# Two-layer multi-head attention with routed experts, causal attention between layers

A Trainium2 kernel in raw Bass, and a series of changes to it. Each change is traced through the code, then its result is given.

The kernel runs two layers, each with layer-normalised projections, a 16-head attention, an output projection and a routed expert stage; a causal attention over 128 columns stands between the layers. Each engine has its own fully unrolled stream, and semaphore counts alone order the streams. In `stage_heads` the tensor engine sends score tiles, head transposes, output projections and row transposes through a ring of three PSUM banks, `RING_BANKS = (0, 1, 7)`, in an order that `ring_entries` computes once. `ring_full` counts the entries written and `ring_read` the entries that vector has read; scalar reads the few entries in `BY_ACT`. Rows are then scattered by expert into blocks of `x_dram`, and the sync engine loads each block's rows and its expert's weights by the index in `blocki`.

## The inputs

The reference program's inputs, by name, type and shape:

~~~text
L0_attn_x: float32 [4, 512, 128]
L0_attn_Wq: float32 [128, 128]
L0_attn_Wk: float32 [128, 128]
L0_attn_Wv: float32 [128, 128]
L0_ffn_ln1_g: float32 [128]
L0_ffn_ln1_b: float32 [128]
L0_ffn_ln2_g: float32 [128]
L0_ffn_ln2_b: float32 [128]
L0_ffn_wq: float32 [128, 128]
L0_ffn_bq: float32 [128]
L0_ffn_wk: float32 [128, 128]
L0_ffn_bk: float32 [128]
L0_ffn_wv: float32 [128, 128]
L0_ffn_bv: float32 [128]
L0_ffn_wo: float32 [128, 128]
L0_ffn_bo: float32 [128]
L0_ffn_gate_w: float32 [128, 8]
L0_ffn_gate_b: float32 [8]
L0_ffn_w1: float32 [8, 128, 512]
L0_ffn_b1: float32 [8, 512]
L0_ffn_w2: float32 [8, 512, 128]
L0_ffn_b2: float32 [8, 128]
~~~

## The kernel

This version passes the check below. Parts that the changes do not touch are left out, as marked.

~~~python
from contextlib import ExitStack
import numpy as np
import concourse.bass as bass
from concourse import mybir
F32 = mybir.dt.float32
BF16 = mybir.dt.bfloat16
I32 = mybir.dt.int32
U32 = mybir.dt.uint32
ALU = mybir.AluOpType
ACT = mybir.ActivationFunctionType
AX = mybir.AxisListType
P = 128
B, T = 4, 512
TT = T // P
NT = B * TT
NH, HD = 16, 8
E, F = 8, 512
FC = F // P
EPS = 1e-5
GROUP = 4
GROUPS = NH // GROUP
PARTS = 3
Q_PART = (0, 0, 0, 1, 1, 2)
K_PART = (0, 1, 2, 0, 1, 0)
RUNS = ((0, 3), (3, 2), (5, 1))
STACK = len(Q_PART) * HD
HALF = P // 2
PAIRS = GROUP // 2
UNITS = TT * PAIRS
LAYER_GROUPS = B * GROUPS
LAYER_UNITS = LAYER_GROUPS * UNITS
LEAD = 14
SLOTS = 2 * GROUPS
VW = HD + 1
TILES = NT + E - 1
COLS = TILES + TILES % 2
LDQK = 4
STORED = 2 * len(RUNS) * 16
_AT, _W = {}, 0
for _name, _n in (("ident", P), ("wq", P), ("wk", P), ("wv", P), ("wo", P), ("aq", P), ("ak", P), ("av", P),
                  ("bv", P), ("bo", P), ("causal", P), ("before", P), ("ones", P), ("gate_w", E), ("gate_b", E),
                  ("g1", 1), ("b1", 1), ("g2", 1), ("b2", 1), ("bq", 1), ("bk", 1), ("iota", E),
                  ("row", 1), ("dump", COLS), ("base", E),
                  ("upto", E * E), ("tops", E), ("tile", COLS), ("starts", COLS * E)):
    _AT[_name] = (_W, _W + _n)
    _W += _n
PARAMS = _W
DEEP = 6
SUMS = (2, 7, 2, 2)
THROUGH = 2
APART, ALONE = (6, 3, 4, 5), (7, 7, 7, 7)
ROW = P + 4
REGION = NT
BLOCKS = E * REGION + E - 1
CLEAR = BLOCKS * ROW // 12
ROUTED = ((0, 12), (12, NT))
EW = F + FC * P + FC + P
NEXT = {(2, 2): 0, (3, 2): 1, (4, 2): 2}
PREPARED = len(NEXT)
def stat_number(layer, rows, b):
    return (layer * 3 + ("x", "ffn", "attn").index(rows)) * B + b + 1
def prep_banks(layer, b):
    if layer == 0:
        return 2, 3, 4, 5
    return ALONE if b < THROUGH else APART
def uses(i):
    return len(range(i % DEEP, TILES, DEEP))
def filled_by(layer, j):
    return 16 * (layer * uses(j % DEEP) + j // DEEP + 1)
class Tally:
    def __init__(self, sem):
        self.sem, self.n = sem, 0
    def add(self, ins, by=1):
        ins.then_inc(self.sem, by)
        self.n += by
        return ins
    def now(self):
        return self.n
def ring_entries():
    order = {}
    def put(*key):
        order[key] = len(order)
    def maxima(e):
        for r in range(2):
            put("max", e, r)
    for e in range(LEAD):
        maxima(e)
        if e == UNITS + 2:
            put("mT", 0)
    for e in range(LAYER_UNITS):
        g, u = divmod(e, UNITS)
        if e + LEAD < LAYER_UNITS:
            maxima(e + LEAD)
        if u == MT_AT and g + 1 < LAYER_GROUPS:
            put("mT", g + 1)
        if u == HEADS_AT and g:
            put("oT", g - 1)
        if u == OUT_AT and g and g % GROUPS == 0:
            put("OT", g // GROUPS - 1)
        if u == WO_AT and g > 1 and g % GROUPS == 1:
            put("wo", g // GROUPS - 1)
        if e in ROWS_AT:
            put("uT", ROWS_AT.index(e))
        if e == LOGITS_AT:
            put("lg", 0)
        if e == RANKS_AT:
            put("rk", 0)
    put("oT", LAYER_GROUPS - 1)
    put("OT", B - 1)
    put("wo", B - 1)
    put("uT", B - 1)
    put("lg", 1)
    put("rk", 1)
    return order
FREE_AT = LAYER_UNITS - LEAD
ROWS_AT, LOGITS_AT, RANKS_AT = (FREE_AT + 2, FREE_AT + 3, FREE_AT + 4), FREE_AT + 7, FREE_AT + 11
MT_AT, HEADS_AT, OUT_AT, WO_AT = 4, 5, 7, 1
RING = ring_entries()
PER = len(RING)
RING_BANKS = (0, 1, 7)
ORDER = list(RING)
BY_ACT = {("OT", b) for b in range(B)} | {("mT", g) for g in range(LAYER_GROUPS)} | {("uT", B - 1)}
DVE_READ = {key: sum(o not in BY_ACT for o in ORDER[:r + 1]) for key, r in RING.items()}
DPER = PER - len(BY_ACT)
def program(nc, x, params, experts, out):
    with ExitStack() as ctx:
        def sb(name, shape, dt=F32):
            return ctx.enter_context(nc.sbuf_tensor(name, shape, dt))
        def sem(name):
            return ctx.enter_context(nc.semaphore(name))
        q_dram = nc.dram_tensor("q_stacks", (B, NH, STACK, T), BF16).ap()
        k_dram = nc.dram_tensor("k_stacks", (B, NH, STACK, T), BF16).ap()
        x_dram = nc.dram_tensor("expert_in", (BLOCKS * P, ROW), F32).ap()
        y_dram = nc.dram_tensor("expert_out", ((NT + COLS) * P, P), F32).ap()
        par = sb("par", [P, PARAMS])
        X = sb("X", [P, NT, P])
        U = sb("U", [P, NT, P])
        N = sb("N", [P, NT, ROW])
        Nb = sb("Nb", [P, 2, TT, P])
        Y = sb("Y", [P, NT, P])
# ... lines 141 to 152 left out
        M = sb("M", [P, 2, TT, GROUP])
# ... lines 154 to 156 left out
        MT = sb("MT", [PARTS * GROUP, 2, T], BF16)
# ... lines 158 to 160 left out
        O = sb("O", [P, TT, P])
        OT = sb("OT", [P, T])
# ... lines 163 to 175 left out
        L = sb("L", [P, NT, E])
# ... lines 177 to 197 left out
        W = [flat[:, i * EW:(i + 1) * EW] for i in range(DEEP)]
# ... lines 199 to 205 left out
        PS = ctx.enter_context(nc.psum_tensor("PS", [P, 8, T], F32))
        def pr(name, rows=P):
            a, b = _AT[name]
            return par[0:rows, a:b]
        S = {n: sem(n) for n in (
# ... lines 211 to 223 left out
        def link(eng, tally, ins):
            tally.add(ins)
            eng.wait_ge(tally.sem, tally.now())
        def ring_bank(key):
            return RING_BANKS[RING[key] % 3]
        def filled(layer, key):
            return layer * PER + RING[key] + 1
        def emptied(layer, key):
            return layer * DPER + DVE_READ[key]
        block = ctx.enter_context(nc.Block())
        @block.sync
        def _(sp):
            def load_x(b):
                sp.dma_start(X[:, b * TT:(b + 1) * TT, :],
                             x[b * T:(b + 1) * T, :].rearrange("(t p) d -> p t d", p=P)).then_inc(S[f"x_loaded{b}"], 16)
# ... lines 239 to 260 left out
            def load_block(j):
                return sp.value_load(blocki[0:1, j:j + 1], min_val=0, max_val=BLOCKS - 1)
            def load_weights(block, j):
                sp.dma_start(W[j % DEEP], experts[bass.ds(block // REGION, 1), :, :].rearrange("o p w -> p (o w)"))\
                    .then_inc(S[f"w_loaded{j % DEEP}"], 16)
            def load_rows(block, j):
                sp.dma_start(xt[:, j % DEEP, :], x_dram.rearrange("(n p) d -> n p d", p=P)[bass.ds(block, 1), :, :]
                             .rearrange("o p d -> p (o d)")).then_inc(S[f"xt_loaded{j % DEEP}"], 16)
            for layer in range(2):
# ... lines 270 to 288 left out
                for g in range(LAYER_GROUPS):
                    load_max(layer, g)
                    ahead = g + GROUPS + 1
                    if ahead < LAYER_GROUPS:
                        if ahead >= SLOTS:
                            sp.wait_ge(S["scores_full"], layer * LAYER_UNITS + (ahead - SLOTS + 1) * UNITS)
                        load_stacks(layer, ahead)
                sp.wait_ge(S["blocks_ready"], layer + 1)
                block = {}
                for j in range(DEEP):
                    block[j] = load_block(j)
                    load_weights(block[j], j)
                for j in range(DEEP, 2 * DEEP):
                    block[j] = load_block(j)
                sp.wait_ge(S["scattered"], 16 * NT * (layer + 1))
                for j in range(DEEP):
                    load_rows(block[j], j)
# ... lines 306 to 323 left out
        def _(pool):
# ... lines 325 to 331 left out
            link(pool, step, last)
            def inverse_deviations(layer, rows, b):
                t = slice(b * TT, (b + 1) * TT)
                pool.wait_ge(S["stat_done"], stat_number(layer, rows, b))
                link(pool, step, nc.gpsimd.tensor_scalar(rstd[:, t, 0], mv[:, t, 1], EPS, 1.0, ALU.add, ALU.mult))
                nc.gpsimd.tensor_tensor(rstd[:, t, 0], rstd[:, t, 0], nhalf[:, t], ALU.pow).then_inc(S["rstd_ready"], 1)
# ... lines 338 to 349 left out
            def split_max(layer, g):
                m = M[:, g % 2, :, :].rearrange("p c (r q) -> p (c r) q", q=PAIRS)
                part = Mp[:, g % 2, :, :, :, :].rearrange("p c r a q -> p (c r) a q")
                rest, none = (t[:, :, :].rearrange("p c (r q) -> p (c r) q", q=PAIRS) for t in (Mr, zero))
                pool.wait_ge(S["ring_read"], emptied(layer, ("max", (g + 1) * UNITS - 1, 1)))
                link(pool, step, nc.gpsimd.tensor_tensor(part[:, :, 0, :], m, none, ALU.add))
                link(pool, step, nc.gpsimd.tensor_tensor(rest, m, part[:, :, 0, :], ALU.subtract))
# ... lines 357 to 406 left out
                        attention_rows(b)
        @block.tensor
        def _(pe):
            ident = pr("ident")
            mm = nc.tensor.matmul
            pe.wait_ge(S["loaded"], 16)
            pe.wait_ge(S["setup_done"], 1)
            def turn_rows(layer, b):
                pe.wait_ge(S["rows_ready"], layer * B + b + 1)
                if layer and b == 0:
                    pe.wait_ge(S["a_o_read"], 2)
                elif layer and b < THROUGH:
                    pe.wait_ge(S["v_read"], layer * B + b)
                for c in range(TT):
                    last = nc.tensor.transpose(PS[:, prep_banks(layer, b)[0], c * P:(c + 1) * P], Nb[:, b % 2, c, :], ident)
                last.then_inc(S["hT_filled"], 1)
            def project_in(layer, b, j):
                n = layer * B + b
                if j == 0:
                    pe.wait_ge(S["hT_ready"], n + 1)
                if layer and b < THROUGH:
                    pe.wait_ge(S["rests_ready"], 2 * n + j)
                elif n and j == 0:
                    pe.wait_ge(S["rests_ready"], 2 * n)
                mm(PS[:, prep_banks(layer, b)[1 + j], :], pr(("wq", "wk")[j]), hT[:, b % 2, :], start=True, stop=True)\
                    .then_inc(S["qkv_filled"], 1)
            def project_v(layer, b):
                n = layer * B + b
                if layer and b < THROUGH:
                    pe.wait_ge(S["rests_ready"], 2 * n + 2)
                elif n:
                    pe.wait_ge(S["v_read"], n)
                for c in range(TT):
                    last = mm(PS[:, prep_banks(layer, b)[3], c * P:(c + 1) * P], hT[:, b % 2, c * P:(c + 1) * P], pr("wv"),
                              start=True, stop=True)
                last.then_inc(S["qkv_filled"], 1)
            def stage_prep(layer):
                if layer:
                    project_in(layer, 1, 0)
                    project_in(layer, 1, 1)
                    project_v(layer, 1)
                for b in range(2 * layer, B - 1):
                    turn_rows(layer, b)
                    project_in(layer, b, 0)
                    project_in(layer, b, 1)
                    project_v(layer, b)
                    if layer == 0 and b == 0:
                        pe.wait_ge(S["gates_ready"], 1)
                        mm(PS[:, 7, 0:E], pr("ones"), gateW[:, :], start=True, stop=True)
                        mm(PS[:, 7, E:2 * E], xT[0][:, :], pr("gate_w"), start=True, stop=True).then_inc(S["gates_full"], 1)
            def stage_heads(layer):
                def free_bank(key):
# ... lines 459 to 464 left out
                    if before[0] == "mT":
                        pe.wait_ge(S["maxT_ready"], layer * LAYER_GROUPS + before[1] + 1)
                    elif before[0] == "OT":
                        pe.wait_ge(S["OT_ready"], layer * B + before[1] + 1)
                    elif before == ("uT", B - 1):
                        pe.wait_ge(S["hT2_ready"], layer + 1)
                    else:
# ... lines 472 to 492 left out
                def scores(e):
# ... lines 494 to 496 left out
                    if u == 0:
                        pe.wait_ge(S[f"max_loaded{g % 2}"], 16 * 2 * (layer * LAYER_GROUPS // 2 + g // 2 + 1))
                    pe.wait_ge(S["exp_done"], layer * LAYER_UNITS + e + 1)
                    for r in range(2):
                        rows = slice(r * HALF, r * HALF + STACK + PARTS)
# ... lines 502 to 504 left out
                def values(g, kc, half):
                    b, q = g // GROUPS, slice(half * (T // 2), (half + 1) * (T // 2))
                    if half == 0:
                        pe.wait_ge(S["exp_done"], layer * LAYER_UNITS + g * UNITS + PAIRS * (kc + 1) + 2)
                        if kc == 0:
                            pe.wait_ge(S["o_read"], layer * LAYER_GROUPS + g)
                    for j in range(GROUP):
                        p, r = divmod(j, 2)
                        h = g % GROUPS * GROUP + j
                        v0 = (kc * NH + h) * VW
                        last = mm(PS[32 * j:32 * j + VW, 6, q], Vall[:, b, v0:v0 + VW], Pb[:, PAIRS * kc + p, r, q],
                                  start=(kc == 0 and half == 0), stop=(kc == TT - 1), skip_group_check=True)
                    if half:
                        last.then_inc(S["pv_done"], 1)
# ... lines 519 to 524 left out
                def outputs_T(b):
                    s = free_bank(("OT", b))
                    pe.wait_ge(S["ring_read"], emptied(layer, ("oT", GROUPS * (b + 1) - 1)))
                    for c in range(TT):
                        last = nc.tensor.transpose(PS[:, s, c * P:(c + 1) * P], O[:, c, :], ident)
                    last.then_inc(S["ring_full"], 1)
                def project(b):
                    s = free_bank(("wo", b))
                    pe.wait_ge(S["OT_ready"], layer * B + b + 1)
                    for c in range(TT):
                        last = mm(PS[:, s, c * P:(c + 1) * P], OT[:, c * P:(c + 1) * P], pr("wo"), start=True, stop=True)
                    last.then_inc(S["ring_full"], 1)
                def rows_T(b):
                    s = free_bank(("uT", b))
                    pe.wait_ge(S["ring_read"], emptied(layer, ("wo", b)))
                    for c in range(TT):
                        last = nc.tensor.transpose(PS[:, s, c * P:(c + 1) * P], U[:, b * TT + c, :], ident)
                    last.then_inc(S["ring_full"], 1)
# ... lines 543 to 570 left out
                else:
                    pe.wait_ge(S["a_v_read"], B)
                    pe.wait_ge(S["a_o_read"], B)
                for e in range(LEAD):
                    maxima(e)
                    if e == 1:
                        turn_rows(layer, B - 1)
                    if e == 2:
                        project_in(layer, B - 1, 0)
                        project_in(layer, B - 1, 1)
                    if e == 3:
                        project_v(layer, B - 1)
                    if e == UNITS + 2:
                        max_columns(0)
# ... lines 585 to 588 left out
                for e in range(LAYER_UNITS):
                    g, u = divmod(e, UNITS)
                    scores(e)
                    if e + LEAD < LAYER_UNITS:
                        maxima(e + LEAD)
                    if g and u == 0:
                        values(g - 1, 2, 1)
                    if g and u == 1:
                        values(g - 1, 3, 0)
                    if u == WO_AT and g > 1 and g % GROUPS == 1:
                        project(g // GROUPS - 1)
                    if g and u == 2:
                        values(g - 1, 3, 1)
                    if u == MT_AT and g + 1 < LAYER_GROUPS:
                        max_columns(g + 1)
                    if u == 4:
                        values(g, 0, 0)
                    if u == 5:
                        values(g, 0, 1)
                        values(g, 1, 0)
                    if u == HEADS_AT and g:
                        head_rows(g - 1)
                    if u == 6:
                        values(g, 1, 1)
                    if u == 7:
                        values(g, 2, 0)
                    if u == OUT_AT and g and g % GROUPS == 0:
                        outputs_T(g // GROUPS - 1)
                    if e in ROWS_AT:
                        rows_T(ROWS_AT.index(e))
                    if e == LOGITS_AT:
                        logits(0)
                    if e == RANKS_AT:
                        ranks(0)
                values(LAYER_GROUPS - 1, 2, 1)
                values(LAYER_GROUPS - 1, 3, 0)
# ... lines 625 to 663 left out
            def stage_attention():
                def front(b, c):
                    hb = hT[:, b % 2, :]
                    if c == 0:
                        pe.wait_ge(S["a_rows"], b + 1)
                        if b:
                            pe.wait_ge(S["a_qk_read"], 2 * b)
                        for t in range(TT):
                            last = nc.tensor.transpose(PS[:, 0, t * P:(t + 1) * P], Nb[:, b % 2, t, :], ident)
                        last.then_inc(S["a_hT_filled"], 1)
                    elif c == 1:
                        pe.wait_ge(S["a_hT_ready"], b + 1)
                        if b:
                            pe.wait_ge(S["a_v_read"], b)
                        mm(PS[:, 1, :], pr("aq"), hb, start=True, stop=True).then_inc(S["a_qkv_full"], 1)
                    elif c == 2:
                        mm(PS[:, 0, :], pr("ak"), hb, start=True, stop=True).then_inc(S["a_qkv_full"], 1)
                    else:
                        pe.wait_ge(S["a_qk_read"], 2 * b + 1)
                        for t in range(TT):
                            last = mm(PS[:, 1, t * P:(t + 1) * P], hb[:, t * P:(t + 1) * P], pr("av"), start=True, stop=True)
                        last.then_inc(S["a_qkv_full"], 1)
                def scores(b, c):
# ... lines 687 to 689 left out
                    if n >= 2:
                        pe.wait_ge(S["a_exp"], n - 1)
                    mm(PS[:, 3 + c % 2, 0:w], AT_q[b % 2][:, c * P:w], AT_k[b % 2][:, 0:w], start=True, stop=False,
                       skip_group_check=True)
# ... lines 694 to 700 left out
                def turn(b, c):
                    pe.wait_ge(S["a_exp"], b * TT + c + 1)
                    if b * TT + c >= 2:
                        turned_read((b * TT + c - 2) // TT, (c - 2) % TT)
# ... lines 705 to 707 left out
                def sums(b, c):
                    turned_read(b, c)
                    if c == 0:
                        pe.wait_ge(S["a_v_read"], b + 1)
                        if b >= 2:
                            pe.wait_ge(S["a_o_read"], (0, 0, 1, 3)[b])
                    for kc in range(c + 1):
                        last = mm(PS[:, SUMS[b], c * P:(c + 1) * P], AT_pT[c % 2][:, kc * P:(kc + 1) * P],
                                  N[:, b * TT + kc, 0:P], start=(kc == 0), stop=(kc == c))
                    if c == TT - 1:
                        last.then_inc(S["a_o_full"], 1)
                for c in range(TT):
                    front(0, c)
                for s in range(B + 1):
                    for c in range(TT):
                        if s < B:
                            scores(s, c)
                        if s:
                            turn(s - 1, c)
                        if s < B - 1:
                            front(s + 1, c)
                        if s and c:
                            sums(s - 1, c - 1)
                        elif s >= 2:
                            sums(s - 2, TT - 1)
                        if (s, c) == (3, 2):
                            turn_rows(1, 0)
                        if (s, c) == (4, 0):
                            project_in(1, 0, 0)
                        if (s, c) == (4, 1):
                            project_in(1, 0, 1)
                        if (s, c) == (4, 2):
                            project_v(1, 0)
                        if (s, c) == (4, 3):
                            turn_rows(1, 1)
                sums(B - 1, TT - 1)
            for layer in range(2):
                stage_prep(layer)
                stage_heads(layer)
                stage_experts(layer)
                if layer == 0:
                    stage_attention()
        @block.scalar
        def _(act):
# ... lines 752 to 754 left out
            act.wait_ge(S["setup_done"], 1)
            def rows(layer, b):
                act.wait_ge(S["rstd_ready"], stat_number(layer, "x", b))
                if b >= 2:
                    act.wait_ge(S["hT_filled"], layer * B + b - 1)
                elif layer:
                    act.wait_ge(S["a_hT_filled"], B)
                for c in range(TT):
                    t = b * TT + c
                    last = activation(Nb[:, b % 2, c, :], X[:, t, :], ACT.Identity, bias=shift[:, t:t + 1], scale=twice[:, t, :])
                last.then_inc(S["rows_ready"], 1)
            def turned(layer, b):
                act.wait_ge(S["hT_filled"], layer * B + b + 1)
                activation(hT[:, b % 2, :], PS[:, prep_banks(layer, b)[0], :], ACT.Identity, bias=pr("b1"), scale=pr("g1"))\
                    .then_inc(S["hT_ready"], 1)
            def firsts(layer, b, j):
                n = layer * B + b
                if n >= 2 and j == 0:
                    act.wait_ge(S[f"parts_stored{b % 2}"], n // 2 * STORED)
                act.wait_ge(S["qkv_filled"], 3 * n + 1 + j)
                activation(parts[:, b % 2, j, 0, :], PS[:, prep_banks(layer, b)[1 + j], :], ACT.Identity, bias=pr(("bq", "bk")[j]))\
                    .then_inc(S["firsts_ready"], 1)
            def mids(layer, b):
                for j in range(2):
                    act.wait_ge(S["rests_ready"], 2 * (layer * B + b) + j + 1)
                    activation(parts[:, b % 2, j, 1, :], rest[:, b % 2, j, :], ACT.Copy).then_inc(S["mids_ready"], 1)
            def stage_prep(layer):
                if layer == 0:
                    rows(0, 0)
                    turned(0, 0)
                    rows(0, 1)
                    firsts(0, 0, 0)
                    firsts(0, 0, 1)
                    turned(0, 1)
                    mids(0, 0)
                    rows(0, 2)
                    firsts(0, 1, 0)
                    firsts(0, 1, 1)
                else:
                    firsts(1, 1, 0)
                    firsts(1, 1, 1)
                    rows(1, 2)
                turned(layer, 2)
                mids(layer, 1)
                rows(layer, 3)
                firsts(layer, 2, 0)
                firsts(layer, 2, 1)
                turned(layer, 3)
                mids(layer, 2)
                firsts(layer, 3, 0)
                firsts(layer, 3, 1)
                mids(layer, 3)
            def stage_heads(layer):
                def turned_max(g):
                    act.wait_ge(S["ring_full"], filled(layer, ("mT", g)))
                    activation(MT[:, g % 2, :], PS[0:PARTS * GROUP, ring_bank(("mT", g)), :].bitcast(BF16)[:, 0:T],
                               ACT.Copy).then_inc(S["maxT_ready"], 1)
                def take_heads(g):
                    act.wait_ge(S["pv_done"], 2 + (layer * LAYER_GROUPS + g + 1) * TT)
                    activation(oS[:, g % 2, :], PS[:, 6, :], ACT.Copy).then_inc(S["o_read"], 1)
                def outputs_T(b):
                    act.wait_ge(S["ring_full"], filled(layer, ("OT", b)))
                    activation(OT[:, :], PS[:, ring_bank(("OT", b)), :], ACT.Copy).then_inc(S["OT_ready"], 1)
                turned_max(0)
                for e in range(LAYER_UNITS):
                    g, u = divmod(e, UNITS)
                    act.wait_ge(S["scores_full"], layer * LAYER_UNITS + e + 1)
                    if g and u % PAIRS == 0:
                        act.wait_ge(S["pv_done"], 2 + (layer * LAYER_GROUPS + g - 1) * TT + u // PAIRS + 1)
                    activation(Pb[:, u, :, :], PS[:, 2 + 2 * (u % 2):4 + 2 * (u % 2), :], ACT.Exp,
                               scale=float(HD) ** -0.5).then_inc(S["exp_done"], 1)
                    if layer == 0 and u == 0 and 0 < g <= 12:
                        if g == 1:
                            act.wait_ge(S["y_zero"], 1)
                        act.dma_start(x_rows[:, (g - 1) * CLEAR:g * CLEAR], Y[:, :, :].rearrange("p t d -> p (t d)")[:, 0:CLEAR])\
                            .then_inc(S["cleared"], 16)
                    if u == 2 and g:
                        take_heads(g - 1)
                    if u == MT_AT and g + 1 < LAYER_GROUPS:
                        turned_max(g + 1)
                    if u == OUT_AT and g and g % GROUPS == 0:
                        outputs_T(g // GROUPS - 1)
                take_heads(LAYER_GROUPS - 1)
                outputs_T(B - 1)
                act.wait_ge(S["ring_full"], filled(layer, ("uT", B - 1)))
                activation(hT2[:, B - 1, :], PS[:, ring_bank(("uT", B - 1)), :], ACT.Copy).then_inc(S["hT2_ready"], 1)
            def stage_experts(layer):
                for j in range(TILES):
                    act.wait_ge(S["mid_full"], layer * TILES + j + 1)
                    for c in range(FC):
# ... lines 845 to 847 left out
            def stage_attention():
                def front(b, c):
                    if c == 0:
                        act.wait_ge(S["a_hT_filled"], b + 1)
                        activation(hT[:, b % 2, :], PS[:, 0, :], ACT.Copy).then_inc(S["a_hT_ready"], 1)
                        return
                    act.wait_ge(S["a_qkv_full"], b * 3 + c)
                    if c == 1:
                        activation(AT_q[b % 2], PS[:, 1, :], ACT.Copy, scale=float(P) ** -0.5).then_inc(S["a_qk_read"], 1)
                    elif c == 2:
                        activation(AT_k[b % 2], PS[:, 0, :], ACT.Copy).then_inc(S["a_qk_read"], 1)
                    else:
                        activation(N[:, b * TT:(b + 1) * TT, 0:P], PS[:, 1, :].rearrange("p (t d) -> p t d", d=P), ACT.Copy).then_inc(S["a_v_read"], 1)
                for c in range(TT):
                    front(0, c)
                for s in range(B + 1):
                    for c in range(TT):
                        if s < B:
                            w = (c + 1) * P
                            act.wait_ge(S["a_max"], s * TT + c + 1)
                            activation(AT_p[s % 2][:, c, 0:w], PS[:, 3 + c % 2, 0:w], ACT.Exp, bias=amx[:, s % 2, c:c + 1],
                                       accum_out=asum[:, s, c:c + 1]).then_inc(S["a_exp"], 1)
                        if s and c == TT - 1:
                            act.wait_ge(S["a_pT_full"], (s - 1) * TT + c + 1)
                            activation(AT_pT[c % 2], PS[:, 5 + c % 2, :], ACT.Copy).then_inc(S["a_pT3_read"], 1)
                        if s < B - 1:
                            front(s + 1, c)
                        if (s, c) == (2, 3):
                            rows(1, 0)
                        if (s, c) == (3, 3):
                            turned(1, 0)
                            rows(1, 1)
                        if (s, c) == (4, 0):
                            firsts(1, 0, 0)
                        if (s, c) == (4, 1):
                            firsts(1, 0, 1)
                        if (s, c) == (4, 2):
                            mids(1, 0)
                        if (s, c) == (4, 3):
                            turned(1, 1)
            for layer in range(2):
                stage_prep(layer)
                stage_heads(layer)
                stage_experts(layer)
                if layer == 0:
                    stage_attention()
        @block.vector
        def _(dve):
            v = nc.vector
# ... lines 897 to 900 left out
            def setup():
# ... lines 902 to 911 left out
                for name, n in (("pv_done", 2), ("exp_done", 2), ("y_ready", 2), ("setup_done", 1)):
                    dve.sem_inc(S[name], n)
            def statistics(layer, rows, b, src):
                for t in range(b * TT, (b + 1) * TT):
                    step.add(v.bn_stats(stats[:, t, :], src[:, t, :]))
# ... lines 917 to 919 left out
                last.then_inc(S["stat_done"], 1)
            def normalise(layer, rows, b, dst, src):
                dve.wait_ge(S["rstd_ready"], stat_number(layer, rows, b))
                for c in range(TT):
                    t = b * TT + c
                    last = v.tensor_scalar(dst[:, c, :], src[:, t, :], mv[:, t, 0:1], rstd[:, t, :], ALU.subtract, ALU.mult)
                return last
            def prep_statistics(layer, b):
                if layer == 0:
                    dve.wait_ge(S[f"x_loaded{b}"], 16)
                statistics(layer, "x", b, X)
            def rests(layer, b, j):
                n = layer * B + b
                dve.wait_ge(S["firsts_ready"], 2 * n + j + 1)
                v.scalar_tensor_tensor(rest[:, b % 2, j, :], PS[:, prep_banks(layer, b)[1 + j], :], pr(("bq", "bk")[j]),
                                       parts[:, b % 2, j, 0, :], ALU.add, ALU.subtract).then_inc(S["rests_ready"], 1)
            def take_values(layer, b):
                n = layer * B + b
                dve.wait_ge(S["qkv_filled"], 3 * n + 3)
                Vb = Vall[:, b, :].rearrange("p (c h w) -> p c h w", h=NH, w=VW)
                v.tensor_tensor(Vb[:, :, :, 0:HD], PS[:, prep_banks(layer, b)[3], :].rearrange("p (c h d) -> p c h d", c=TT, d=HD),
                                pr("bv").rearrange("p (h d) -> p h d", d=HD).unsqueeze(1).to_broadcast([P, TT, NH, HD]),
                                ALU.add).then_inc(S["v_read"], 1)
            def thirds(layer, b):
                n = layer * B + b
                dve.wait_ge(S["mids_ready"], 2 * n + 1)
                v.tensor_tensor(parts[:, b % 2, 0, 2, :], rest[:, b % 2, 0, :], parts[:, b % 2, 0, 1, :],
                                ALU.subtract).then_inc(S["q_parts"], 1)
# ... lines 948 to 951 left out
            def stage_heads(layer):
# ... lines 953 to 968 left out
                def row_max(e):
                    g, u = divmod(e, UNITS)
                    p, c = divmod(u, TT)
                    for r in range(2):
                        j = r * PAIRS + p
                        dve.wait_ge(S["ring_full"], filled(layer, ("max", e, r)))
                        v.tensor_reduce(M[:, g % 2, c, j:j + 1], PS[:, ring_bank(("max", e, r)), :], AX.X, ALU.max, negate=True)\
                            .then_inc(S["ring_read"], 1)
                def normalise_heads(g):
                    dve.wait_ge(S["ring_full"], filled(layer, ("oT", g)))
                    bank = PS[:, ring_bank(("oT", g)), :].rearrange("p (c j w) -> p c j w", c=TT, j=GROUP)
                    if g:
                        dve.wait_ge(S["ring_read"], emptied(layer, ("oT", g - 1)))
                    link(dve, step, v.reciprocal(rden[:, :, :, :], bank[:, :, :, HD:HD + 1]))
                    h0 = (g % GROUPS) * GROUP * HD
                    v.tensor_tensor(O[:, :, h0:h0 + GROUP * HD].rearrange("p c (j d) -> p c j d", d=HD),
                                    bank[:, :, :, 0:HD], rden[:, :, :, :].to_broadcast([P, TT, GROUP, HD]),
                                    ALU.mult).then_inc(S["ring_read"], 1)
                def project(b):
                    dve.wait_ge(S["u_biased"], layer * B + b + 1)
                    dve.wait_ge(S["ring_full"], filled(layer, ("wo", b)))
                    Ub = U[:, b * TT:(b + 1) * TT, :].rearrange("p c d -> p (c d)")
                    v.tensor_tensor(Ub, PS[:, ring_bank(("wo", b)), :], Ub, ALU.add).then_inc(S["ring_read"], 1)
                def take_rows(b):
                    dve.wait_ge(S["ring_full"], filled(layer, ("uT", b)))
                    v.tensor_copy(hT2[:, b, :], PS[:, ring_bank(("uT", b)), :]).then_inc(S["ring_read"], 1)
                def rows(b):
                    normalise(layer, "ffn", b, N[:, b * TT:(b + 1) * TT, 0:P], U).then_inc(S["n_ready"], 1)
                def means(part):
# ... lines 998 to 1028 left out
                def tile_table():
# ... lines 1030 to 1034 left out
                    link(dve, step, v.tensor_copy(nt[:, :], nti[:, :]))
                    link(dve, step, v.tensor_tensor(lowers[:, :, :], nt[:, :].unsqueeze(1).to_broadcast([P, E, E]),
                                                    pr("upto").rearrange("p (a b) -> p a b", b=E), ALU.mult))
                    step.add(v.tensor_reduce(ends[:, :], lowers[:, :, :], AX.X, ALU.add))
                    link(dve, step, v.tensor_tensor(skip[:, :], pr("tops"), nt[:, :], ALU.subtract))
                    link(dve, step, v.tensor_tensor(passed[:, :, :], pr("starts").rearrange("p (j e) -> p j e", e=E),
                                                    ends[:, :].unsqueeze(1).to_broadcast(spread), ALU.is_ge))
                    link(dve, step, v.tensor_tensor(jumps[:, :, :], passed[:, :, :], skip[:, :].unsqueeze(1).to_broadcast(spread), ALU.mult))
                    link(dve, step, v.tensor_reduce(blockf[:, :], jumps[:, :, :], AX.X, ALU.add))
                    v.tensor_tensor(blocki[:, :], blockf[:, :], pr("tile"), ALU.add).then_inc(S["blocks_ready"], 1)
                    step.add(v.tensor_tensor(blockf[:, :], blockf[:, :], pr("tile"), ALU.add))
                    link(dve, step, v.tensor_tensor(step_up[:, :], limit[:, 1:E + 1], limit[:, 0:E], ALU.subtract))
                    link(dve, step, v.tensor_tensor(jumps[:, :, :], passed[:, :, :], step_up[:, :].unsqueeze(1).to_broadcast(spread), ALU.mult))
                    link(dve, step, v.tensor_reduce(lastf[:, :], jumps[:, :, :], AX.X, ALU.add))
                    link(dve, step, v.scalar_tensor_tensor(lastf[:, :], blockf[:, :], float(P), lastf[:, :], ALU.mult, ALU.subtract))
                    link(dve, step, v.tensor_scalar(lastf[:, :], lastf[:, :], pr("row"), limit[:, 0:1], ALU.add, ALU.subtract))
                    link(dve, step, v.scalar_tensor_tensor(dump[:, :], lastf[:, :], 0.0, pr("dump"), ALU.is_ge, ALU.mult))
                for e in range(LEAD):
                    row_max(e)
                    if e == 1:
                        thirds(layer, 2)
                    if e == 2:
                        prepare(layer, 3)
                    if e == 3:
                        thirds(layer, 3)
                for e in range(LAYER_UNITS):
                    g, u = divmod(e, UNITS)
                    if e + LEAD < LAYER_UNITS:
                        row_max(e + LEAD)
                    if u == HEADS_AT and g:
                        normalise_heads(g - 1)
                    if u == WO_AT and g > 1 and g % GROUPS == 1:
                        project(g // GROUPS - 1)
                    if e == FREE_AT:
                        for b in range(B - 1):
                            dve.wait_ge(S["ring_read"], emptied(layer, ("wo", b)))
                            statistics(layer, "ffn", b, U)
                    if e in ROWS_AT:
                        take_rows(ROWS_AT.index(e))
                    if e == ROWS_AT[-1]:
                        means(0)
                        rows(0)
                    if e == LOGITS_AT:
                        choose(0)
                        rows(1)
                        rows(2)
                    if e == RANKS_AT:
                        place(0)
# ... lines 1083 to 1091 left out
            def stage_experts(layer):
                done = layer * TILES
                for b in range(B):
                    t = slice(b * TT, (b + 1) * TT)
                    add_half(X[:, t, :], U[:, t, :])
                def turned(j):
                    dve.wait_ge(S["xt_full"], done + j + 1)
                    step.add(v.tensor_tensor(tok_out[:, j:j + 1], xt[:, j % DEEP, P:P + 1], dump[:, j:j + 1], ALU.max))
                    v.tensor_scalar(xT[j % 2][:, :], PS[:, j % 2, 0:P], pr("g2"), pr("b2"), ALU.mult, ALU.add).then_inc(S["xT_ready"], 1)
# ... lines 1101 to 1112 left out
            def add_half(dst, src):
                return v.scalar_tensor_tensor(dst.rearrange("p t d -> p (t d)"), src.rearrange("p t d -> p (t d)"), 0.5,
                                              dst.rearrange("p t d -> p (t d)"), ALU.mult, ALU.add)
# ... lines 1116 to 1119 left out
            def stage_attention():
# ... lines 1121 to 1124 left out
                def maxima(b, c):
                    w = (c + 1) * P
                    dve.wait_ge(S["a_s_full"], b * TT + c + 1)
                    bank = PS[:, 3 + c % 2, :]
                    v.tensor_reduce(amx[:, b % 2, c:c + 1], bank[:, 0:w], AX.X, ALU.max, negate=True).then_inc(S["a_max"], 1)
                def turned(b, c):
                    w = (c + 1) * P
                    dve.wait_ge(S["a_pT_full"], b * TT + c + 1)
                    v.tensor_copy(AT_pT[c % 2][:, 0:w], PS[:, 5 + c % 2, 0:w]).then_inc(S["a_pT_read"], 1)
                def add_up(b):
                    dve.wait_ge(S["a_o_full"], b + 1)
                    t = slice(b * TT, (b + 1) * TT)
                    link(dve, step, v.reciprocal(arec[:, :, 0], asum[:, b, :]))
                    v.tensor_tensor(tmp[:, :, :], PS[:, SUMS[b], :].rearrange("p (c d) -> p c d", d=P),
                                    arec[:, :, :].to_broadcast([P, TT, P]), ALU.mult).then_inc(S["a_o_read"], 1)
                    dve.wait_ge(S["a_o_read"], b + 1)
                    link(dve, step, v.tensor_tensor(X[:, t, :], X[:, t, :], tmp[:, :, :], ALU.add))
                for b in range(B):
                    updated(b)
                for s in range(B + 1):
                    for c in range(TT):
                        if s < B:
                            maxima(s, c)
                        if s and c < TT - 1:
                            turned(s - 1, c)
                        if c == 1 and s >= 2:
                            add_up(s - 2)
                        if (s, c) in NEXT:
                            prep_statistics(1, NEXT[s, c])
                        if (s, c) == (4, 0):
                            rests(1, 0, 0)
                        if (s, c) == (4, 1):
                            rests(1, 0, 1)
                        if (s, c) == (4, 2):
                            take_values(1, 0)
                        if (s, c) == (4, 3):
                            thirds(1, 0)
                add_up(B - 1)
            for layer in range(2):
                stage_heads(layer)
                stage_experts(layer)
                if layer == 0:
                    stage_attention()
            for b in range(B):
                finish_ffn(1, b)
def kernel(**inputs):
# ... lines 1171 to 1208 left out
    aps = [nc.dram_tensor(n, v.shape, F32, kind="ExternalInput").ap() for n, v in arrays.items()]
    out = nc.dram_tensor("out", (B * T, P), F32, kind="ExternalOutput").ap()
# ... lines 1211 to 1214 left out
~~~

## The check

Each version is built for the chip and then run in the instruction-level simulator with its race detector on. The run must end, and the outputs must be finite and agree with the reference within bounds. A version can fail by a data race (a PSUM bank conflict among them), a semaphore race, a deadlock, NaN or inf, wrong values, a read of memory that it has not written, or a refusal by the build. The simulator fills memory that was never written with NaN and refuses most reads of bytes that still belong to an earlier tile.

## Change 1, to the kernel above

~~~diff
--- before.py
+++ after.py
@@ -413,9 +413,7 @@
             pe.wait_ge(S["setup_done"], 1)
             def turn_rows(layer, b):
                 pe.wait_ge(S["rows_ready"], layer * B + b + 1)
-                if layer and b == 0:
-                    pe.wait_ge(S["a_o_read"], 2)
-                elif layer and b < THROUGH:
+                if layer and 0 < b < THROUGH:
                     pe.wait_ge(S["v_read"], layer * B + b)
                 for c in range(TT):
                     last = nc.tensor.transpose(PS[:, prep_banks(layer, b)[0], c * P:(c + 1) * P], Nb[:, b % 2, c, :], ident)
@@ -442,8 +440,7 @@
                 last.then_inc(S["qkv_filled"], 1)
             def stage_prep(layer):
                 if layer:
-                    project_in(layer, 1, 0)
-                    project_in(layer, 1, 1)
+                    pe.wait_ge(S["a_exp"], B * TT)
                     project_v(layer, 1)
                 for b in range(2 * layer, B - 1):
                     turn_rows(layer, b)
@@ -730,16 +727,20 @@
                             sums(s - 1, c - 1)
                         elif s >= 2:
                             sums(s - 2, TT - 1)
+                        if (s, c) == (3, 1):
+                            turn_rows(1, 0)
                         if (s, c) == (3, 2):
-                            turn_rows(1, 0)
+                            project_in(1, 0, 0)
+                        if (s, c) == (3, 3):
+                            project_in(1, 0, 1)
                         if (s, c) == (4, 0):
-                            project_in(1, 0, 0)
+                            project_v(1, 0)
                         if (s, c) == (4, 1):
-                            project_in(1, 0, 1)
+                            turn_rows(1, 1)
                         if (s, c) == (4, 2):
-                            project_v(1, 0)
+                            project_in(1, 1, 0)
                         if (s, c) == (4, 3):
-                            turn_rows(1, 1)
+                            project_in(1, 1, 1)
                 sums(B - 1, TT - 1)
             for layer in range(2):
                 stage_prep(layer)
@@ -790,10 +791,6 @@
                     rows(0, 2)
                     firsts(0, 1, 0)
                     firsts(0, 1, 1)
-                else:
-                    firsts(1, 1, 0)
-                    firsts(1, 1, 1)
-                    rows(1, 2)
                 turned(layer, 2)
                 mids(layer, 1)
                 rows(layer, 3)
@@ -874,17 +871,22 @@
                             front(s + 1, c)
                         if (s, c) == (2, 3):
                             rows(1, 0)
+                        if (s, c) == (3, 1):
+                            turned(1, 0)
+                        if (s, c) == (3, 2):
+                            firsts(1, 0, 0)
+                            rows(1, 1)
                         if (s, c) == (3, 3):
-                            turned(1, 0)
-                            rows(1, 1)
+                            firsts(1, 0, 1)
                         if (s, c) == (4, 0):
-                            firsts(1, 0, 0)
+                            mids(1, 0)
                         if (s, c) == (4, 1):
-                            firsts(1, 0, 1)
+                            turned(1, 1)
+                            rows(1, 2)
                         if (s, c) == (4, 2):
-                            mids(1, 0)
+                            firsts(1, 1, 0)
                         if (s, c) == (4, 3):
-                            turned(1, 1)
+                            firsts(1, 1, 1)
             for layer in range(2):
                 stage_prep(layer)
                 stage_heads(layer)
@@ -1151,13 +1153,12 @@
                             add_up(s - 2)
                         if (s, c) in NEXT:
                             prep_statistics(1, NEXT[s, c])
+                        if (s, c) == (3, 2):
+                            rests(1, 0, 0)
+                        if (s, c) == (3, 3):
+                            rests(1, 0, 1)
                         if (s, c) == (4, 0):
-                            rests(1, 0, 0)
-                        if (s, c) == (4, 1):
-                            rests(1, 0, 1)
-                        if (s, c) == (4, 2):
                             take_values(1, 0)
-                        if (s, c) == (4, 3):
                             thirds(1, 0)
                 add_up(B - 1)
             for layer in range(2):
~~~

The change moves layer 1's preparation of batches 0 and 1 earlier into the attention stage on three engines, and removes the `a_o_read` wait from `turn_rows`. Two things are to be checked: whether `add_up(1)` has read `PS` bank 7 before `turn_rows(1, 0)` writes it, and whether the `rests_ready` count awaited by `project_in(1, 1, 1)` is reachable before `sums(B - 1, TT - 1)` is issued.

`SUMS = (2, 7, 2, 2)` puts `sums(1, c)` in `PS` bank 7, and `prep_banks(1, 0)` returns `ALONE`, bank 7 as well. PE issues `sums(1, 3)` at (3, 0) and `turn_rows(1, 0)` at (3, 1); vector reads the sums in `add_up(1)` at its own (3, 1). The transposes wait only for `rows_ready` at 5, which scalar's `rows(1, 0)` gives at (2, 3). `scores(3, 1)` asks for 12 `a_exp`, also scalar's (2, 3), and `sums(2, 0)` asks for one `a_o_read`, which `add_up(0)` supplies. No wait asks for the second, so PE can write bank 7 while `add_up(1)` has yet to read it. The Trainium skill's PSUM page calls the two at once a collision; the sums can also be lost.

`project_in(1, 1, 1)` waits for `rests_ready` at 2 * 5 + 1 = 11. Vector's attention steps supply numbers 9 and 10, then end in `add_up(B - 1)`, which needs `sums(B - 1, TT - 1)`, queued behind that wait. This circle is a second fault, but (3, 1) comes before (4, 3).

Verdict: it fails with a data race.

Result: the version failed with a data race.

~~~text
PsumBankConflict: PSUM bank conflict (core 0): DVE READ(PS) and the earlier PE WRITE(PS) both use PSUM bank 7, partitions 0-31, and nothing orders them: the earlier instruction is PE instruction #1612 and engine DVE is only synchronized with PE instructions through #1607. Two engines may not access one 2048-byte PSUM bank within the same 32-partition quadrant at the same time, reads included and whether or not their bytes overlap (here partitions 0-127 on PE and 0-127 on DVE): the bank is one single-ported RAM per partition and the hardware does not arbitrate. On trn2 the NEFF runs to completion and NRT reports TRAINIUM_NC_ERROR_TYPE_PSUM_COLLISION (NRT_EXEC_COMPLETED_WITH_ERR, code 1004), a colliding read can return corrupted data and a colliding Activation or DVE write is mostly dropped; measured for every pairing of a PE write, an Activation read or write and a DVE read or write in one block, clean across quadrants and across banks. Order the two with a semaphore wait, or put them on different banks. (neuron-cc's scheduler fences such pairs, in a pass concourse does not run; Tile serializes the accesses to each PSUM bank.)
[cut]
~~~

## Change 2, to the kernel above

~~~diff
--- before.py
+++ after.py
@@ -50,7 +50,7 @@
 THROUGH = 2
 APART, ALONE = (6, 3, 4, 5), (7, 7, 7, 7)
 ROW = P + 4
-REGION = NT
+REGION = 16
 BLOCKS = E * REGION + E - 1
 CLEAR = BLOCKS * ROW // 12
 ROUTED = ((0, 12), (12, NT))
@@ -95,9 +95,9 @@
             put("mT", g + 1)
         if u == HEADS_AT and g:
             put("oT", g - 1)
-        if u == OUT_AT and g and g % GROUPS == 0:
+        if u == OUT_AT and g > 1 and g % GROUPS == 1:
             put("OT", g // GROUPS - 1)
-        if u == WO_AT and g > 1 and g % GROUPS == 1:
+        if u == WO_AT and g > 2 and g % GROUPS == 2:
             put("wo", g // GROUPS - 1)
         if e in ROWS_AT:
             put("uT", ROWS_AT.index(e))
@@ -112,9 +112,9 @@
     put("lg", 1)
     put("rk", 1)
     return order
-FREE_AT = LAYER_UNITS - LEAD
+FREE_AT = LAYER_UNITS - LEAD + 1
 ROWS_AT, LOGITS_AT, RANKS_AT = (FREE_AT + 2, FREE_AT + 3, FREE_AT + 4), FREE_AT + 7, FREE_AT + 11
-MT_AT, HEADS_AT, OUT_AT, WO_AT = 4, 5, 7, 1
+MT_AT, HEADS_AT, OUT_AT, WO_AT = 4, 6, 3, 3
 RING = ring_entries()
 PER = len(RING)
 RING_BANKS = (0, 1, 7)
@@ -595,7 +595,7 @@
                         values(g - 1, 2, 1)
                     if g and u == 1:
                         values(g - 1, 3, 0)
-                    if u == WO_AT and g > 1 and g % GROUPS == 1:
+                    if u == WO_AT and g > 2 and g % GROUPS == 2:
                         project(g // GROUPS - 1)
                     if g and u == 2:
                         values(g - 1, 3, 1)
@@ -612,7 +612,7 @@
                         values(g, 1, 1)
                     if u == 7:
                         values(g, 2, 0)
-                    if u == OUT_AT and g and g % GROUPS == 0:
+                    if u == OUT_AT and g > 1 and g % GROUPS == 1:
                         outputs_T(g // GROUPS - 1)
                     if e in ROWS_AT:
                         rows_T(ROWS_AT.index(e))
@@ -832,7 +832,7 @@
                         take_heads(g - 1)
                     if u == MT_AT and g + 1 < LAYER_GROUPS:
                         turned_max(g + 1)
-                    if u == OUT_AT and g and g % GROUPS == 0:
+                    if u == OUT_AT and g > 1 and g % GROUPS == 1:
                         outputs_T(g // GROUPS - 1)
                 take_heads(LAYER_GROUPS - 1)
                 outputs_T(B - 1)
@@ -1041,8 +1041,8 @@
                                                     ends[:, :].unsqueeze(1).to_broadcast(spread), ALU.is_ge))
                     link(dve, step, v.tensor_tensor(jumps[:, :, :], passed[:, :, :], skip[:, :].unsqueeze(1).to_broadcast(spread), ALU.mult))
                     link(dve, step, v.tensor_reduce(blockf[:, :], jumps[:, :, :], AX.X, ALU.add))
-                    v.tensor_tensor(blocki[:, :], blockf[:, :], pr("tile"), ALU.add).then_inc(S["blocks_ready"], 1)
-                    step.add(v.tensor_tensor(blockf[:, :], blockf[:, :], pr("tile"), ALU.add))
+                    link(dve, step, v.tensor_tensor(blockf[:, :], blockf[:, :], pr("tile"), ALU.add))
+                    v.tensor_scalar(blocki[:, :], blockf[:, :], 0.0, float(BLOCKS - 1), ALU.max, ALU.min).then_inc(S["blocks_ready"], 1)
                     link(dve, step, v.tensor_tensor(step_up[:, :], limit[:, 1:E + 1], limit[:, 0:E], ALU.subtract))
                     link(dve, step, v.tensor_tensor(jumps[:, :, :], passed[:, :, :], step_up[:, :].unsqueeze(1).to_broadcast(spread), ALU.mult))
                     link(dve, step, v.tensor_reduce(lastf[:, :], jumps[:, :, :], AX.X, ALU.add))
@@ -1063,7 +1063,7 @@
                         row_max(e + LEAD)
                     if u == HEADS_AT and g:
                         normalise_heads(g - 1)
-                    if u == WO_AT and g > 1 and g % GROUPS == 1:
+                    if u == WO_AT and g > 2 and g % GROUPS == 2:
                         project(g // GROUPS - 1)
                     if e == FREE_AT:
                         for b in range(B - 1):
~~~

The change writes `REGION` as 16, clamps `blocki`, and shifts the steps for `oT`, `OT`, `wo` and `FREE_AT` on the engines that take them. Two things are to be checked: whether `outputs_T(b)` reads `O` before `normalise_heads` overwrites it for the next batch, and whether vector's `project(2)` precedes the `FREE_AT` wait on `ring_read`, with every engine following `RING` order.

`outputs_T(0)` now stands at group 5, u 3, step 43. The last writer of batch 0, `normalise_heads(3)`, runs at step 38, and `outputs_T(0)` waits for its `ring_read`. `normalise_heads(4)`, which overwrites columns 0 to 31 of `O`, is at step 46 and waits for `ring_full` at `filled(layer, ("oT", 4))`. That count includes the OT entry of step 43. The Trainium skill's TensorE page states that matmuls complete in program order, so `O` has been read by then. Batches 1 and 2 repeat this 32 and 64 steps later.

Vector's `project(2)` needs group 14, u 3, step 115, and `FREE_AT` is 128 - 14 + 1 = 115. The `project` branch stands above the `FREE_AT` branch, so its increment is issued before the wait. OT and wo fall in different groups and never share a step. At steps 118 and 126 oT precedes uT and rk in `RING`, on PE and on vector alike.

`REGION` keeps the value of `NT`, and the clamp reads a linked `blockf` within `load_block`'s own bounds.

Verdict: it passes the check.

Result: the version passed the check.

## Change 3, on top of change 2

~~~diff
--- before.py
+++ after.py
@@ -112,9 +112,9 @@
     put("lg", 1)
     put("rk", 1)
     return order
-FREE_AT = LAYER_UNITS - LEAD + 1
+FREE_AT = LAYER_UNITS - LEAD
 ROWS_AT, LOGITS_AT, RANKS_AT = (FREE_AT + 2, FREE_AT + 3, FREE_AT + 4), FREE_AT + 7, FREE_AT + 11
-MT_AT, HEADS_AT, OUT_AT, WO_AT = 4, 6, 3, 3
+MT_AT, HEADS_AT, OUT_AT, WO_AT = 4, 5, 7, 1
 RING = ring_entries()
 PER = len(RING)
 RING_BANKS = (0, 1, 7)
~~~

The change restores `FREE_AT`, `HEADS_AT`, `OUT_AT` and `WO_AT` to earlier values while keeping the later group conditions for `OT` and `wo`. Two things are to be checked: whether vector's `project(2)` precedes the `FREE_AT` wait on `ring_read`, and whether `outputs_T(b)` reads all of `O` before `normalise_heads(GROUPS * (b + 1))` writes its columns.

Vector's `project(2)` needs g 14 and u 1, step 113. `FREE_AT` is 128 - 14 = 114, so the waits for wo 0 to 2 come one step after the last of the three projections, at steps 49, 81 and 113. PE and `ring_entries` carry the same conditions, and this place holds.

`outputs_T(0)` needs g 5 and u 7, step 47. `normalise_heads(4)` needs g 5 and u 5, step 45; its `h0` is 0, so it writes batch 1's heads into columns 0 to 31 of `O`, which has no batch index. The wait in `outputs_T(0)` that concerns `O` is for oT 3, read at step 37. In `RING`, oT 4 is followed by two entries of max 60, two of max 61, then OT 0. With three banks, OT 0 takes the bank of `("max", 60, 1)`, which vector reads at step 46, behind `normalise_heads(4)`.

The overwrite therefore comes before the transposes. `OT` for batch 0 carries four heads of batch 1, which `project(0)` mixes into `U`. Steps 77 and 79, then 109 and 111, do the same to batches 1 and 2.

Verdict: it gives wrong values.

Result: the version gave wrong values.

~~~text
output 0 (4, 512, 128): relative error 3.435e-01 (under 2e-2 is asked for); farthest at (2, 7, 57): -1.7467390298843384 for -8.368962287902832
~~~

## Change 4, on top of change 2

~~~diff
--- before.py
+++ after.py
@@ -1041,8 +1041,8 @@
                                                     ends[:, :].unsqueeze(1).to_broadcast(spread), ALU.is_ge))
                     link(dve, step, v.tensor_tensor(jumps[:, :, :], passed[:, :, :], skip[:, :].unsqueeze(1).to_broadcast(spread), ALU.mult))
                     link(dve, step, v.tensor_reduce(blockf[:, :], jumps[:, :, :], AX.X, ALU.add))
-                    link(dve, step, v.tensor_tensor(blockf[:, :], blockf[:, :], pr("tile"), ALU.add))
-                    v.tensor_scalar(blocki[:, :], blockf[:, :], 0.0, float(BLOCKS - 1), ALU.max, ALU.min).then_inc(S["blocks_ready"], 1)
+                    v.tensor_tensor(blocki[:, :], blockf[:, :], pr("tile"), ALU.add).then_inc(S["blocks_ready"], 1)
+                    step.add(v.tensor_tensor(blockf[:, :], blockf[:, :], pr("tile"), ALU.add))
                     link(dve, step, v.tensor_tensor(step_up[:, :], limit[:, 1:E + 1], limit[:, 0:E], ALU.subtract))
                     link(dve, step, v.tensor_tensor(jumps[:, :, :], passed[:, :, :], step_up[:, :].unsqueeze(1).to_broadcast(spread), ALU.mult))
                     link(dve, step, v.tensor_reduce(lastf[:, :], jumps[:, :, :], AX.X, ALU.add))
~~~

The change computes `blocki` directly as `blockf` plus `tile`, without the clamp, and updates `blockf` in place afterwards. Two things are to be checked: whether every `blocki` entry lies between 0 and `BLOCKS - 1` when `load_block` reads it, and whether the in-place `blockf` update follows the `blocki` read and completes before `lastf` is computed from it.

`blockf` sums `skip`, that is `tops` minus `nt`, over the experts whose `ends` a position has passed, and `tile` adds the position. `block // REGION` gives each expert 16 blocks, so a passed expert moves the index by 16 minus its tile count, which is never negative for 2048 rows. Sixteen scatters of 128 rows per layer fill at least 16 tiles, and the farthest position is `TILES - 1` = 22. The largest index is 22 + 8 * 16 - 16 = 134, exactly `BLOCKS - 1`. The clamp removed here cut no entry up to that position.

The `blocki` instruction follows the `link` on the reduction, so it reads a finished `blockf`. The in-place addition is next on vector, and the same two instructions stand in this order in the kernel above, which passes the check. `step.add` counts that addition, and the `link` on `step_up` waits for a tally that includes it. Two further links pass before `scalar_tensor_tensor` forms `lastf`, so it reads `blockf` complete, with `tile` added once.

Verdict: it passes the check.

Result: the version passed the check.

## Change 5, to the kernel above

~~~diff
--- before.py
+++ after.py
@@ -50,7 +50,7 @@
 THROUGH = 2
 APART, ALONE = (6, 3, 4, 5), (7, 7, 7, 7)
 ROW = P + 4
-REGION = NT
+REGION = 16
 BLOCKS = E * REGION + E - 1
 CLEAR = BLOCKS * ROW // 12
 ROUTED = ((0, 12), (12, NT))
@@ -1041,8 +1041,8 @@
                                                     ends[:, :].unsqueeze(1).to_broadcast(spread), ALU.is_ge))
                     link(dve, step, v.tensor_tensor(jumps[:, :, :], passed[:, :, :], skip[:, :].unsqueeze(1).to_broadcast(spread), ALU.mult))
                     link(dve, step, v.tensor_reduce(blockf[:, :], jumps[:, :, :], AX.X, ALU.add))
-                    v.tensor_tensor(blocki[:, :], blockf[:, :], pr("tile"), ALU.add).then_inc(S["blocks_ready"], 1)
-                    step.add(v.tensor_tensor(blockf[:, :], blockf[:, :], pr("tile"), ALU.add))
+                    link(dve, step, v.tensor_tensor(blockf[:, :], blockf[:, :], pr("tile"), ALU.add))
+                    v.tensor_scalar(blocki[:, :], blockf[:, :], 0.0, float(BLOCKS - 1), ALU.max, ALU.min).then_inc(S["blocks_ready"], 1)
                     link(dve, step, v.tensor_tensor(step_up[:, :], limit[:, 1:E + 1], limit[:, 0:E], ALU.subtract))
                     link(dve, step, v.tensor_tensor(jumps[:, :, :], passed[:, :, :], step_up[:, :].unsqueeze(1).to_broadcast(spread), ALU.mult))
                     link(dve, step, v.tensor_reduce(lastf[:, :], jumps[:, :, :], AX.X, ALU.add))
~~~

The change writes `REGION` as 16 and derives `blocki` by clamping the already updated `blockf` to the range 0 to `BLOCKS - 1`. Two things are to be checked: whether the `blockf` addition has completed before the clamp reads it and signals `blocks_ready`, and whether `REGION` agrees with the `tops`, `starts` and `tile` tables and the size of `x_dram`.

`link` adds an instruction to `step` and then makes vector wait for the whole tally. The `blockf` addition is linked, so it has finished when `tensor_scalar` reads it. The `blocks_ready` increment hangs on `tensor_scalar` itself, and sync waits for `layer + 1` of them before the first `load_block`, so it reads a finished `blocki`. The bounds 0 and `BLOCKS - 1` are the `min_val` and `max_val` of `load_block`; an entry that the load accepts is not moved. `lastf` reads `blockf` after three more links, with `tile` added once.

`NT` is `B * TT` = 4 * 4 = 16, so `REGION` keeps its value. `BLOCKS` is 8 * 16 + 7 = 135, `x_dram` has 135 * 128 rows of `ROW` = 132, and `CLEAR` is 17820 // 12 = 1485, so twelve clears cover the 17820 words per partition. `tops`, `starts` and `tile` are sized by `E` and `COLS`, which do not contain `REGION`, and any value in them taken from `REGION` or `NT` is 16 in both cases. `block // REGION` divides by the same 16.

Verdict: it passes the check.

Result: the version passed the check.
